# A change to a kernel

A Trainium2 kernel in raw Bass. Each change is traced through the code before it is run; then its result is given, and at the end why.

## The inputs

From the reference program:

~~~python
kernel_name = 'mk_xattn_ffn_d4_seqx_r4_f731e7'
~~~

The reference program's inputs, by name, type and shape:

~~~text
x: float32 [2, 1024, 256]
ctx_1024: float32 [2, 64, 256]
itok_BxS_8_8191: int32 [2, 1024]
itok_BxS2_1_8191: int32 [2, 64]
mask_BxSxS2_if1: int32 [2, 1024, 64]
L0_xattn_w_cq: float32 [256]
L0_xattn_b_cq: float32 []
L0_xattn_w_c: float32 [256]
L0_xattn_b_c: float32 []
L0_xattn_w_q: float32 [256]
L0_xattn_b_q: float32 []
L0_xattn_W_l: float32 [256, 1024]
L0_xattn_b_l: float32 [256]
L0_ffn_wqkv: float32 [2, 256, 1536]
L0_ffn_q_scale: float32 [2, 64]
L0_ffn_k_scale: float32 [2, 64]
L0_ffn_wo: float32 [2, 512, 256]
L0_ffn_ln_g: float32 [2, 256]
L0_ffn_ln_b: float32 [2, 256]
L0_ffn_w1: float32 [2, 256, 1364]
L0_ffn_b1: float32 [2, 1364]
L0_ffn_w2: float32 [2, 682, 256]
L0_ffn_b2: float32 [2, 256]
L1_ffn_w_router: float32 [8, 256]
L1_ffn_w_gate: float32 [512, 256]
L1_ffn_w_down: float32 [8, 256, 512]
L2_xattn_w_q: float32 [256, 256]
L2_xattn_b_q: float32 [256]
L2_xattn_w_k: float32 [256, 256]
L2_xattn_b_k: float32 [256]
L2_xattn_w_v: float32 [256, 256]
L2_xattn_b_v: float32 [256]
L2_xattn_w_o: float32 [256, 256]
L2_xattn_b_o: float32 [256]
L2_ffn_clip_x: float32 [1]
L2_ffn_clip_down: float32 [1]
L2_ffn_w_gate: float32 [704, 256]
L2_ffn_w_up: float32 [704, 256]
L2_ffn_w_down: float32 [256, 704]
L3_xattn_W_q: float32 [256, 256]
L3_xattn_W_k: float32 [256, 256]
L3_xattn_W_v: float32 [256, 256]
L3_xattn_W_o: float32 [256, 256]
L3_ffn_gate_w: float32 [256, 8]
L3_ffn_w1: float32 [8, 256, 512]
L3_ffn_w2: float32 [8, 512, 256]
~~~

## The kernel

This version passes the check below. Parts that the changes do not touch are left out, as marked.

~~~python
from contextlib import ExitStack
import numpy as np
import concourse.bass as bass
from concourse import mybir
ALU = mybir.AluOpType
ACT = mybir.ActivationFunctionType
AX = mybir.AxisListType
F32 = mybir.dt.float32
BF16 = mybir.dt.bfloat16
I32 = mybir.dt.int32
U32 = mybir.dt.uint32
P = 128
# ... lines 13 to 20 left out
class Signal:
    def __init__(self, sem):
        self.sem, self.base, self.per = sem, LIFT, 0
# ... lines 24 to 26 left out
    def at(self, turn, k=1):
        return turn * self.per + (self.base + k)
    def before(self, turn, k=1):
        return turn * self.per + (self.base + k - self.per)
    def close(self, turns=1):
        self.base += self.per * turns
class Chain:
    def __init__(self, sem):
        self.sem = sem
# ... lines 36 to 52 left out
class Signals:
    def __init__(self, new):
        self.ln_var = new("ln_var")
        self.ln_rstd = new("ln_rstd")
# ... lines 57 to 131 left out
        self.cT_kept = new("cT_kept")
# ... lines 133 to 206 left out
def stats_pool(e, p, it, b):
    s, k = e.s, it + b * TILES
    p.wait_ge(s.ln_var.sem, s.ln_var.at(it, b + 1))
    p.tensor_tensor(e.rstd[:, bass.ds(k, 1)], flat(e.mean_var[:, bass.ds(k, 1), 1:2]), e.neg_half[:, 0:1], ALU.pow)\
     .then_inc(s.ln_rstd.sem, 1)
# ... lines 212 to 223 left out
def group_stats_pool(e, p, g):
    s, own = e.s, slice(g * GROUP, (g + 1) * GROUP)
    p.wait_ge(s.ln_var.sem, s.ln_var.at(0, g + 1))
    p.tensor_tensor(e.rstd[:, own], e.mean_var[:, own, 1], e.neg_half[:, 0:GROUP], ALU.pow).then_inc(s.ln_rstd.sem, 1)
# ... lines 228 to 312 left out
    def __init__(self, e, ctx):
        sb = memory(e, ctx, "l0_xattn_in")
        self.w_l = sb("w_l", [P, 8, D])
        self.wcol = sb("wcol", [P, DCH, 3])
        self.b3 = sb("b3", [P, 3])
        self.b_l = sb("b_l", [P, D])
        super().__init__(e, "l0_xattn", ((self.w_l, "L0_W_l"), (self.wcol, "L0_w3"), (self.b3, "L0_b3")))
        self.rows = ((self.b_l, "L0_b_l"),)
        self.all += 16 * len(self.rows)
def prologue(e, following):
# ... lines 323 to 329 stand in the diff
                own = slice(g * GROUP, (g + 1) * GROUP)
# ... lines 331 to 337 stand in the diff
            load_ahead(e, sp, following)
            for to, of in following.rows:
                sp.dma_start(to[:], e.dram[of].broadcast_to((P, D))).then_inc(following.loaded, 16)
        @block.gpsimd
        def _(p):
            chain = e.chain["pool"]
            chain.begin(p)
            chain.link(p.memset(e.neg_half[:], -0.5))
            p.memset(e.ones[:], 1.0)
            for g in range(GROUPS):
# ... lines 348 to 359 left out
    end(1, s.ln_var, s.ln_rstd)
def l0_xattn(e, given, ffn):
    nc, s, d, ps = e.nc, e.s, e.dram, e.ps
    with ExitStack() as ctx:
# ... lines 364 to 375 left out
        uv = sb("uv", [P, 2, 2, D])
        uvT = sb("uvT", [P, 2, 4, P])
        top = sb("top", [P, BATCH])
        gtop = sb("gtop", [BATCH, 1])
        gtop_row = sb("gtop_row", [BATCH, P])
        ngtop = sb("ngtop", [P, BATCH])
        b_att = sb("b_att", [P, ALL_TILES])
        b_att_sum = sb("b_att_sum", [P, BATCH])
        rden = sb("rden", [P, BATCH])
        q2c = sb("q2c", [P, BATCH, DCH])
# ... lines 386 to 392 stand in the diff
            s.prep_psum.each(1)
            @block.tensor
            def _(pe):
                pe.wait_ge(given.loaded, given.all)
                for ch in range(DCH):
                    mm = pe.matmul(ps[0][0:1, 0:BATCH * CTX], wcol[:, ch, 2:3], e.ctxT[:, ch, :, :],
                                   start=ch == 0, stop=ch == DCH - 1)
                mm.then_inc(s.prep_psum.sem, 1)
            @block.vector
            def _(v):
# ... lines 403 to 406 left out
                dve.begin(v)
                dve.link(v.memset(q_bias[:], 0.0))
                dve.link(v.tensor_reduce(b_sum[:], b3[0:1, :], AX.X, ALU.add))
                v.wait_ge(s.prep_psum.sem, s.prep_psum.at(0))
                v.tensor_scalar(q_bias[0:1, :], ps[0][0:1, 0:BATCH * CTX], b_sum[0:1, 0:1], None, ALU.add)
        s.prep_psum.close()
        both = (s.c_kept, s.cT_kept, s.c_ready, s.cT_psum, s.cT_ready, s.scores_psum, s.max_ready, s.probsT_psum, s.probsT_ready,
                s.mix_ready, s.out_psum, s.x_done, s.bias_added)
        each = (s.probs_ready, s.mix_psum, s.mixT_psum, s.mixT_ready)
        begin(1, *both)
# ... lines 417 to 423 stand in the diff
                sp.dma_start(ffn.rot[:], d["rotary"]).then_inc(ffn.rot_loaded, 16)
                load_up(sp, ffn.w1, d["L0_w1"][0:1], ffn.w1_loaded)
            @block.tensor
            def _(pe):
                def transposes(it):
                    pe.wait_ge(s.c_ready.sem, s.c_ready.at(it))
                    pe.wait_ge(s.cT_ready.sem, s.cT_ready.before(it))
                    for b in range(BATCH):
                        for ch in range(DCH):
                            mm = pe.transpose(ps[C_BANK][:, (b * DCH + ch) * P:(b * DCH + ch + 1) * P], e.cs[:, b, ch * P:(ch + 1) * P], e.ident[:])
# ... lines 434 to 493 left out
            def _(act_):
                def copy_c(it):
                    act_.wait_ge(s.cT_psum.sem, s.cT_psum.at(it))
                    act_.wait_ge(s.scores_psum.sem, s.scores_psum.before(it))
                    act_.wait_ge(s.cT_kept.sem, s.cT_kept.before(it))
# ... lines 499 to 532 left out
            def _(v):
# ... lines 534 to 551 left out
                    v.wait_ge(s.mixT_psum.sem, s.mixT_psum.before(it, 2))
                    for b in range(BATCH):
                        v.wait_ge(s.mix_psum.sem, s.mix_psum.at(it, b + 1))
                        u = v.tensor_scalar(uv[:, b, 0, :], ps[MIX + b][:, 0:D], a_rec[:, b:b + 1], None, ALU.mult)
                    dve.link(u)
                    v.wait_ge(s.c_kept.sem, s.c_kept.at(it))
                    v.tensor_tensor(uv[:, :, 1, :], uv[:, :, 0, :], pair_of(c_all[:], it), ALU.mult).then_inc(s.mix_ready.sem, 1)
                def add(it):
                    v.wait_ge(s.out_psum.sem, s.out_psum.at(it))
                    v.wait_ge(s.bias_added.sem, s.bias_added.at(it))
# ... lines 562 to 567 stand in the diff
                    normal(three)
                    maxima(two)
                    mixed(one)
                def step(one, two, three, four):
                    if three is not None:
                        maxima(three)
                    if four is not None:
                        normal(four)
                    if two is not None:
                        mixed(two)
# ... lines 578 to 580 left out
            def _(p):
                with p.Fori(0, TILES) as it:
                    p.wait_ge(s.c_ready.sem, s.c_ready.at(it))
                    p.tensor_copy(pair_of(c_all[:], it), e.cs[:]).then_inc(s.c_kept.sem, 1)
                    p.tensor_tensor(pair_of(e.x[:], it), pair_of(e.x[:], it), b_l[:].unsqueeze(1).broadcast_to((P, BATCH, D)), ALU.add)\
                     .then_inc(s.bias_added.sem, 1)
                    p.wait_ge(s.cT_ready.sem, s.cT_ready.at(it))
                    p.tensor_copy(pair_of(cT_all[:], it), e.cT[:].rearrange("p b c n -> p b (c n)")).then_inc(s.cT_kept.sem, 1)
        end(TILES, *both, *each)
        s.max_ready.each(2)
        for n in (s.allreduce, s.maxima_turned, s.maximum_spread, s.probs_ready, s.mix_ready):
            n.each(1)
# ... lines 593 to 599 stand in the diff
                v.tensor_reduce(top[:], nmax[:].rearrange("p (b t) -> p b t", b=BATCH), AX.X, ALU.min, negate=True)\
                 .then_inc(s.max_ready.sem, 1)
                turned_maximum_dve(e, v, gtop[:], gtop_row[:], BATCH, 2)
                v.tensor_scalar(ngtop[:], ps[2][:, P:P + BATCH], -1.0, None, ALU.mult).then_inc(s.max_ready.sem, 1)
                v.wait_ge(s.sums_psum.sem, s.sums_psum.at(0, 1))
                v.tensor_copy(weighted[:], ps[1][:, 0:D]).then_inc(s.mix_ready.sem, 1)
                dve.link(v.reciprocal(rden[:], ps[0][:, 0:BATCH]))
                v.wait_ge(s.sums_psum.sem, s.sums_psum.at(0, 2))
                for b in range(BATCH):
                    dve.link(v.tensor_scalar(q2c[:, b, :], ps[3 + b][:, 0:DCH], rden[:, b:b + 1], 1.0 / SPREAD, ALU.mult, ALU.mult))
                for b in range(BATCH):
                    for ch in range(DCH):
                        v.scalar_tensor_tensor(w_c[:, b, ch, :], w_l[:, 6 + ch, :], q2c[:, b, ch:ch + 1],
                                               w_l[:, ch, :], ALU.mult, ALU.add)
            @block.scalar
            def _(act_):
                act_.wait_ge(s.max_ready.sem, s.max_ready.at(0, 2))
                for b in range(BATCH):
                    ex = nc.scalar.activation(b_att[:, b * TILES:(b + 1) * TILES], nmax[:, b * TILES:(b + 1) * TILES], ACT.Exp,
                                              bias=ngtop[:, b:b + 1], scale=-1.0, accum_out=b_att_sum[:, b:b + 1])
                ex.then_inc(s.probs_ready.sem, 1)
            @block.tensor
            def _(pe):
                turned_maximum_pe(e, pe, top[:], gtop_row[:], BATCH, 2)
                pe.wait_ge(s.probs_ready.sem, s.probs_ready.at(0))
                pe.matmul(ps[0][:, 0:BATCH], e.ones[:], b_att_sum[:], start=True, stop=True)
                each = ALL_TILES // PARTS_OF_SUM
                for n in range(each):
                    for part in range(PARTS_OF_SUM):
                        k = part * each + n
                        mm = pe.matmul(ps[1][part * SPREAD:(part + 1) * SPREAD, 0:D], b_att[:, k:k + 1].broadcast_to((P, SPREAD)),
                                       c_all[:, k, :], start=n == 0, stop=n == each - 1, skip_group_check=True)
                mm.then_inc(s.sums_psum.sem, 1)
                pe.wait_ge(s.mix_ready.sem, s.mix_ready.at(0))
                for ch in range(DCH):
                    for b in range(BATCH):
                        own = slice(b * P // BATCH, (b + 1) * P // BATCH)
                        mm = pe.matmul(ps[3 + b][:, ch:ch + 1], weighted[own, ch * P:(ch + 1) * P], e.ones[own, 0:1],
                                       start=ch == 0, stop=True, skip_group_check=True)
                mm.then_inc(s.sums_psum.sem, 1)
        for n in (s.allreduce, s.maxima_turned, s.maximum_spread, s.probs_ready, s.sums_psum, s.max_ready, s.mix_ready):
            n.close()
# ... lines 642 to 648 stand in the diff
                    pe.wait_ge(s.ln_var.sem, s.ln_var.at(it - OUT_BANKS))
                    for b in range(BATCH):
                        for ch in range(DCH):
                            mm = pe.matmul(ps[2 + it % OUT_BANKS][:, b * D:(b + 1) * D], cT_all[:, it + b * TILES, ch * P:(ch + 1) * P],
                                           w_c[:, b, ch, :], start=ch == 0, stop=ch == DCH - 1, skip_group_check=True)
                    mm.then_inc(s.out_psum.sem, 1)
            @block.vector
            def _(v):
                dve.begin(v)
                for it in range(TILES):
# ... lines 659 to 670 left out
            def _(p):
# ... lines 672 to 681 left out
                for it in range(TILES):
                    p.wait_ge(s.ln_var.sem, s.ln_var.at(it))
                    p.tensor_tensor(e.rstd[:, it::TILES], e.mean_var[:, it::TILES, 1], e.neg_half[:, 0:BATCH], ALU.pow).then_inc(s.ln_rstd.sem, 1)
        end(TILES, *each)
HEADS, DH = 8, 64
# ... lines 687 to 709 left out
def l0_ffn(e, ffn):
    nc, s, d, ps = e.nc, e.s, e.dram, e.psum
    dve, act, pool = (e.chain[n] for n in ("dve", "act", "pool"))
    with ExitStack() as ctx:
# ... lines 714 to 744 left out
        h2 = sb("h2", [P, BATCH, D])
        h2T = sb("h2T", [P, DCH, BATCH, P])
        gate = sb("gate", [P, FCH, P])
        ff = sb("ff", [P, FCH, P])
        w1_loaded, rot_loaded = ffn.w1_loaded, ffn.rot_loaded
        turns = LAYERS * HALF
        four = (s.ys_ready, s.yT_psum, s.hT_ready, s.qk_psum, s.v_psum, s.sq_ready, s.v_ready, s.ss_ready, s.norm_ready, s.q_norm_ready,
                s.rot_ready, s.qkT_psum, s.qT_ready, s.kT_ready, s.rden_ready, s.rden_wide, s.mixed_psum, s.mix_ready, s.mixT_psum,
                s.mixT_ready, s.out_psum, s.y1_ready, s.shift_psum, s.shift_var, s.shift_rstd, s.h2_ready, s.h2T_psum,
                s.h2T_ready, s.y1b_ready, s.ffn_out, s.y_done)
        begin(4, *four)
        begin(16, s.scores_psum, s.bias_ready, s.probs_ready, s.probsT_psum)
        begin(8, s.pT_act, s.pT_dve)
        begin(4, s.ln_var, s.ln_rstd)
        begin(4 * FPAIRS, s.hid_psum, s.gate_ready, s.ff_ready)
        class Item:
            def __init__(self, layer, i, q, opens=False, closes=False):
                self.opens, self.closes, self.q = opens and q < BATCH, closes, q
                self.layer, self.i, self.turn = layer, i, layer * HALF + i
                self.odd, self.b, self.k = q // 2, q % 2, q + 1
                self.t = i * 2 + self.odd
        Q, K = 0, 1
        Q_T, K_T = 0, 1
        SCORES, RDEN_T, MIXED, OUT, SHIFTED, H2_T = 2, 2, 3, 4, 4, 5
        V, HIDDEN, DOWN, Y_T = 6, (6, 7, 6), 7, 3
        def layers(engine, order, columns, first, step):
# ... lines 771 to 786 left out
                    one, two, three = (Item(layer, i, q, True) for q in range(3))
                    first(one)
                    step(None, None, one, two)
                    step(None, one, two, three)
            with engine.Fori(0, LAYERS - 1) as layer:
                turns_of(layer, False)
                with engine.Fori(HALF - 1, HALF) as i:
                    with engine.Fori(0, 1) as start:
                        turn(layer, i, (layer + 1, start), True)
            with engine.Fori(LAYERS - 1, LAYERS) as layer:
# ... lines 797 to 803 stand in the diff
                    first = layer * HALF
                    sp.wait_ge(s.rot_ready.sem, s.rot_ready.at(first, 0))
                    sp.dma_start(rot[:], d["rotary"]).then_inc(rot_loaded, 16)
                    sp.wait_ge(s.hid_psum.sem, s.hid_psum.at(first, 0))
                    load_up(sp, w1, d["L0_w1"][bass.ds(layer, 1)], w1_loaded)
            @block.gpsimd
            def _(p):
                def rstd_of(i, q):
                    m = Item(LAYERS - 1, i, q)
                    k = m.t + m.b * TILES
                    p.wait_ge(s.ln_var.sem, s.ln_var.at(i, m.k))
                    p.tensor_tensor(e.rstd[:, bass.ds(k, 1)], flat(e.mean_var[:, bass.ds(k, 1), 1:2]), e.neg_half[:, 0:1], ALU.pow)\
                     .then_inc(s.ln_rstd.sem, 1)
# ... lines 817 to 999 left out
            def _(a):
# ... lines 1001 to 1055 left out
                def gates(m, pair):
                    a.wait_ge(s.hid_psum.sem, s.hid_psum.at(m.turn, FPAIRS * (m.k - 1) + pair + 1))
                    a.wait_ge(s.ff_ready.sem, s.ff_ready.at(m.turn, FPAIRS * (m.k - 2) + pair + 1))
                    for j in (2 * pair, 2 * pair + 1):
                        col, of = 2 * DCH + FCH + j, (2 * (j % 2) + 1) * P
                        if j < FCH - 1:
                            g = nc.scalar.activation(gate[:, j, :], ps[:, HIDDEN[pair], of:of + P], ACT.Gelu, bias=cols[:, col:col + 1])
                        else:
                            g = nc.scalar.activation(gate[0:LAST, j, :], ps[GATE_UNITS, HIDDEN[pair], 2 * P:3 * P], ACT.Gelu,
                                                     bias=cols[GATE_UNITS, col:col + 1])
                    g.then_inc(s.gate_ready.sem, 1)
                def load_table(func):
                    act.link(nc.scalar.activation(unused[:], zero, func))
                def first(new):
                    copy_hT(new)
                def step(old, now, new, after):
                    if now:
                        if now.opens and now.q == 0:
                            norm_columns(now)
                        probs(now)
                    if new:
                        squares(new)
                    if now:
                        copy_pT(now)
                    if new:
                        copy_v(new)
                    if now:
# ... lines 1083 to 1097 left out
            def _(v):
# ... lines 1099 to 1217 left out
                    v.wait_ge(s.ffn_out.sem, s.ffn_out.at(m.turn, m.k))
                    v.wait_ge(s.y1b_ready.sem, s.y1b_ready.at(m.turn, m.k))
                    to = e.x if m.closes else y
                    v.tensor_tensor(tile_of(to, m.t, m.b), ps[:, DOWN, 0:D], y1b[:, m.b, :], ALU.add).then_inc(s.y_done.sem, 1)
                def stats_of(i, q):
                    m = Item(LAYERS - 1, i, q)
                    k = m.t + m.b * TILES
                    v.wait_ge(s.y_done.sem, s.y_done.at(m.turn, m.k))
                    dve.link(v.memset(e.bn[:, m.b, :], 0.0))
                    dve.link(v.bn_stats(e.bn[:, m.b, :], tile_of(e.x, m.t, m.b)))
                    dve.link(v.bn_aggr(e.mv[:, m.b, :], e.bn[:, m.b, :]))
                    v.tensor_tensor(flat(e.mean_var[:, bass.ds(k, 1), :]), e.mv[:, m.b, :], e.zero_eps[:], ALU.add).then_inc(s.ln_var.sem, 1)
                def first(new):
                    take_y(new)
                    v.wait_ge(ffn.loaded, ffn.all)
                    for i in range(HALF):
                        v.tensor_copy(mask_even[:, i, :], mask32[:, min(i, 1), :])
                def step(old, now, new, after):
                    if now:
                        maxima(now)
                        copy_pT(now, 0)
                        reciprocals(now)
                        copy_pT(now, 1)
                    if new and new.opens and new.q == 0 and new.closes:
                        tables(new.layer)
                    if new:
# ... lines 1244 to 1275 left out
        end(HALF, s.ln_var, s.ln_rstd)
# ... lines 1277 to 1283 left out
def l1_xattn(e, *following):
    nc, s, ps = e.nc, e.s, e.ps
    dve = e.chain["dve"]
    with ExitStack() as ctx:
        sb = memory(e, ctx, "l1_xattn")
        first_mask = sb("first_mask", [P, CTX])
        mask = sb("causal", [P, TILES, CTX], BF16)
        a = sb("a", [P, BATCH, CTX])
        den = sb("a_den", [P, BATCH])
        rec = sb("a_rec", [P, BATCH])
        nmax = sb("nmax", [P, BATCH])
        aT = sb("aT", [P, P])
# ... lines 1296 to 1302 stand in the diff
                load_ahead(e, sp, *following)
            @block.tensor
            def _(pe):
                pe.wait_ge(s.mask_ready.sem, s.mask_ready.at(0))
                def transposes(it):
                    for b in range(BATCH):
                        transpose_c(e, pe, it, b, b)
                def scores(it):
                    for b in range(BATCH):
                        pe.wait_ge(s.cT_ready.sem, s.cT_ready.at(it, b + 1))
# ... lines 1313 to 1369 left out
            def _(v):
# ... lines 1371 to 1382 left out
                         .then_inc(s.max_ready.sem, 1)
                def reciprocals(it):
                    for b in range(BATCH):
                        v.wait_ge(s.probs_ready.sem, s.probs_ready.at(it, b + 1))
                        v.reciprocal(rec[:, b:b + 1], den[:, b:b + 1]).then_inc(s.mix_ready.sem, 1)
                def add(it):
                    for b in range(BATCH):
                        v.wait_ge(s.mix_ready.sem, s.mix_ready.at(it, b + 1))
                        v.wait_ge(s.mix_psum.sem, s.mix_psum.at(it, b + 1))
                        dve.link(v.scalar_tensor_tensor(tile_of(e.x, it, b), ps[6 + b][:, 0:D], rec[:, b:b + 1],
                                                        tile_of(e.x, it, b), ALU.mult, ALU.add))
                        stats_dve(e, v, it, b)
                def first(new, after):
                    normal(new)
                    normal(after)
                    maxima(new)
                def step(now, new, after):
                    reciprocals(now)
                    if new is not None:
                        maxima(new)
                    if after is not None:
                        normal(after)
                    add(now)
                turns_of_tiles(v, dve, first, step)
            @block.gpsimd
            def _(p):
# ... lines 1409 to 1455 left out
def route(e, ctx, stage, given, plan, n_tiles, w_gate=None, spare=None):
# ... lines 1457 to 1498 left out
    if not dropping:
        filled = sb("filled", [P, E8, ALL_TILES])
        ends = sb("ends", [P, 2, E8])
        base = sb("base", [P, E8])
        past = sb("past", [P, n_tiles, E8])
        expert_f = sb("expert_f", [P, n_tiles])
    LOGITS, SUMS, PLACES, HIDDEN = 2, 3, 4, 5
    HBANKS = 3
    table_rows = plan.table.rearrange("(t p) d -> p t d", p=P)
    begin(ALL_TILES, s.c_ready, s.hidden_psum, s.hidden_ready)
# ... lines 1509 to 1515 stand in the diff
                sp.wait_ge(s.ones_set.sem, s.ones_set.at(0))
                for g in range(GROUPS):
                    sp.dma_start(plan.in_pairs[:, g * ITEMS // GROUPS:(g + 1) * ITEMS // GROUPS, :],
                                 rows[:, ALL_TILES:ALL_TILES + ITEMS // (2 * GROUPS), :].rearrange("p t (a d) -> p (t a) d", d=D))\
                      .then_inc(plan.cleared, 16)
                for g in range(PAIRS):
                    sp.wait_ge(s.hidden_ready.sem, s.hidden_ready.at(0, 2 * g + 2))
                    sp.dma_start(table_rows[:, 2 * g:2 * g + 2, :], rows[:, 2 * g:2 * g + 2, :]).then_inc(plan.table_kept, 16)
            else:
                for g in range(PAIRS):
# ... lines 1526 to 1590 left out
        def _(v):
            dve.begin(v)
            v.wait_ge(s.ln_rstd.sem, s.ln_rstd.base)
# ... lines 1594 to 1651 left out
            else:
                dve.link(v.tensor_tensor(filled[:], count.unsqueeze(2).broadcast_to((P, E8, ALL_TILES)),
                                         const[:, of_p][:, 0:ALL_TILES].unsqueeze(1).broadcast_to((P, E8, ALL_TILES)), ALU.is_gt))
                dve.link(v.tensor_reduce(base[:], filled[:], AX.X, ALU.add))
                dve.link(v.tensor_copy(ends[:, 0, :], base[:]))
# ... lines 1657 to 1661 left out
                dve.link(v.tensor_tensor(base[:], ends[:, at, :], base[:], ALU.subtract))
                dve.link(v.tensor_scalar(base[:], base[:], float(P), None, ALU.mult))
                dve.link(v.tensor_tensor(rank[:], rank[:], base[:].unsqueeze(1).broadcast_to((P, ALL_TILES, E8)), ALU.add))
# ... lines 1665 to 1821 left out
            cp = v.tensor_copy(ffn.d_row[:], ps[self.BANK + 1][:, 0:D])
        cp.then_inc(s.up_w_ready.sem, 1)
def shared_hidden_experts(e, ctx, stage, plan, w_down, quantiser):
    nc, s, ps = e.nc, e.s, e.ps
    n_tiles, rows, pairs = DROPPING_TILES, plan.rows, plan.pairs
    hT = memory(e, ctx, stage)("hT", [P, 2, MCH, P])
    gathered = [e.dma_sem(f"{stage}_gathered{t}") for t in range(n_tiles)]
    scattered = e.dma_sem(f"{stage}_scattered")
    OUT = 3
    SCALED_FROM, CLIPPED_FROM, TURNED_FROM = 1, 4, 11
# ... lines 1832 to 1838 stand in the diff
            def gather(t):
                p.indirect_dma_start(rows[:, t, :], None, plan.table, bass.IndirectOffsetOnAxis(ap=plan.token[:, t:t + 1], axis=0))\
                 .then_inc(gathered[t], 16)
            p.wait_ge(plan.table_kept, 16 * PAIRS)
            p.wait_ge(plan.cleared, 16 * GROUPS)
            for t in range(HIDDEN_AHEAD):
                gather(t)
            for t in range(n_tiles):
                if t + HIDDEN_AHEAD < n_tiles:
                    gather(t + HIDDEN_AHEAD)
# ... lines 1849 to 1900 left out
def own_experts(e, ctx, stage, plan, n_tiles, up_weight, down_weight):
# ... lines 1902 to 1905 left out
    c_all, rows, pairs, expert_of, token, to_pair = plan.c_all, plan.rows, plan.pairs, plan.expert_of, plan.token, plan.to_pair
    row = sb("row", [P, WIDTH, D])
    rowT = sb("rowT", [P, WIDTH, DCH, P])
    upT = sb("upT", [P, WIDTH, MCH, P])
    y = sb("y", [P, WIDTH, D])
    per = DCH * MOE_HID // D
    up_w = c_all[:, 0:WIDTH * per, :].rearrange("p (j a) d -> p j (a d)", j=WIDTH)
    gathered = [e.dma_sem(f"{stage}_gathered{j}") for j in range(WIDTH)]
    scattered = [e.dma_sem(f"{stage}_scattered{j}") for j in range(WIDTH)]
    three = (s.row_copied, s.rowT_psum, s.rowT_ready, s.up_psum, s.upT_ready, s.down_psum, s.y_copied, s.up_w_ready, s.y_free)
# ... lines 1916 to 1922 stand in the diff
                p.indirect_dma_start(rows[:, t, :], None, plan.table, bass.IndirectOffsetOnAxis(ap=token[:, t:t + 1], axis=0))\
                 .then_inc(gathered[t % WIDTH], 16)
            def gather_behind(t):
                turn, j = divmod(t, WIDTH)
                if t + WIDTH < n_tiles:
                    p.wait_ge(s.row_copied.sem, s.row_copied.at(turn, j + 1))
                    gather(t + WIDTH)
            def landed(t):
                p.wait_ge(scattered[t % WIDTH], 16 * (t // WIDTH + 1))
                p.sem_inc(s.y_free.sem, 1)
# ... lines 1933 to 2025 left out
                    copy_weights(after)
            v.wait_ge(plan.table_kept, 16 * PAIRS)
            pipeline(v, dve, turns, WIDTH, Slots, first, step)
    end(turns, *three)
def experts_return(e, stage, plan, back, with_stats):
    nc, s = e.nc, e.s
    dve, pool = e.chain["dve"], e.chain["pool"]
    returned = [e.dma_sem(f"{stage}_returned{t}") for t in range(TILES)]
    begin(1, s.x_done)
    if with_stats:
# ... lines 2036 to 2042 stand in the diff
                sp.dma_start(back.rearrange("p (b t c) d -> p b t (c d)", b=BATCH, c=CHOICES)[:, :, t, :],
                             plan.in_pairs.rearrange("p (b t c) d -> p b t (c d)", b=BATCH, c=CHOICES)[:, :, t, :]).then_inc(returned[t], 16)
            if not with_stats:
                for t in range(TILES):
                    sp.wait_ge(s.x_done.sem, s.x_done.at(t))
                    sp.dma_start(by_batch(e.out)[:, :, t, :], by_batch(e.x[:])[:, :, t, :]).then_inc(e.stored, 16)
                sp.wait_ge(e.stored, TILES * 16)
        @block.gpsimd
        def _(p):
            def first_choice(t):
# ... lines 2053 to 2055 left out
            def rstd(g):
# ... lines 2057 to 2060 left out
                p.tensor_tensor(by_batch(e.rstd[:].unsqueeze(2))[:, :, two, 0], var, e.neg_half[:, 0:2 * BATCH].rearrange("p (b t) -> p b t", b=BATCH),
                                ALU.pow).then_inc(s.ln_rstd.sem, 1)
# ... lines 2063 to 2102 left out
    if with_stats:
        end(TILES, s.ln_var, s.gate_ready, s.bias_added)
        end(TILES // 2, s.ln_rstd)
# ... lines 2106 to 2120 left out
    def __init__(self, e, ctx, name, biased, before=None):
# ... lines 2122 to 2141 left out
def cross_attention(e, name, biased, sink, given, *following):
    nc, s, ps = e.nc, e.s, e.ps
    dve, pool = e.chain["dve"], e.chain["pool"]
    with ExitStack() as ctx:
# ... lines 2146 to 2176 left out
            of_slope = nc.dram_tensor("slope_parts", (PARTS, BH, CTX), BF16).ap()
            of_key = nc.dram_tensor("key_parts", (PARTS, BH, CTX), BF16).ap()
            parts_stored, rows_loaded = e.dma_sem("parts_stored"), e.dma_sem("rows_loaded")
        once = (s.prep_ready, s.norm_ready, s.kT_ready, s.v_ready) + (() if biased else (s.ones_set,))
        two = (s.c_ready, s.cT_psum, s.cT_ready, s.scores_psum, s.max_ready, s.probs_ready, s.rden_ready, s.scaled, s.probsT_psum, s.probsT_ready,
               s.mixT_psum, s.mixT_ready, s.out_psum, s.x_done, s.ln_var, s.ln_rstd,
               s.q_psum, s.q_ready) + ((s.bias_added,) if biased else ())
        begin(1, *once)
        begin(2, s.prep_psum, *two)
        CQ, MO, SCORES, PROBS_T, KEYS, VALUES = 0, 1, 2, 6, 6, 7
# ... lines 2187 to 2193 stand in the diff
                if not biased:
                    sp.wait_ge(s.prep_ready.sem, s.prep_ready.at(0))
                    for to, of in ((of_query, query_parts), (of_slope, slope_parts), (of_key, key_parts)):
                        sp.dma_start(to.rearrange("i r n -> r i n"), of[:]).then_inc(parts_stored, 16)
                    sp.wait_ge(s.ones_set.sem, s.ones_set.at(0))
                    sp.wait_ge(parts_stored, 3 * 16)
                    for at in (0, P // 2):
                        for j in range(PARTS):
                            own = slice(at + PARTS * j, at + PARTS * (j + 1))
                            sp.dma_start(query_rows[own].rearrange("i t p -> i (t p)"), of_query.rearrange("i t p -> i (t p)"))\
# ... lines 2204 to 2319 left out
                    act_.wait_ge(s.out_psum.sem, s.out_psum.before(m.it, m.k))
                    nc.scalar.copy(flat(oT[:, m.b, :, :]), ps[MO][:, 0:D]).then_inc(s.mixT_ready.sem, 1)
                def step(behind):
                    behind(exp, 3)
                    behind(copy_probsT, 4)
                    behind(copy_c, 1)
                    behind(copy_oT, 4)
                    behind(normal, 0)
                    behind(copy_qT, 1)
                each_tile(step)
            @block.vector
            def _(v):
                dve.begin(v)
                v.scalar_tensor_tensor(less_mean[:], e.mean_var[:, :, 0], -1.0, e.rstd[:], ALU.mult, ALU.mult).then_inc(s.norm_ready.sem, 1)
                if not biased:
                    def in_parts(parts, of, left):
                        for i in range(PARTS):
                            dve.link(v.tensor_copy(parts[:, i, :], of))
                            if i < PARTS - 1:
                                dve.link(v.tensor_tensor(left, of, parts[:, i, :], ALU.subtract))
                                of = left
                    v.wait_ge(given.loaded, given.all)
                    dve.link(v.tensor_copy(pos_f[0:ALL_TILES, :], query_pos[:]))
                    in_parts(query_parts, pos_f[0:ALL_TILES, :], rest[0:ALL_TILES, :])
                    dve.link(v.tensor_scalar(slope_f[:], slopes[:].broadcast_to((BH, CTX)), -1.0, None, ALU.mult))
                    in_parts(slope_parts, slope_f[:], rest[:, 0:CTX])
# ... lines 2346 to 2416 left out
            def _(p):
# ... lines 2418 to 2429 left out
                def rstd(m):
# ... lines 2431 to 2433 left out
                    p.tensor_tensor(e.rstd[:, k:k + 1], e.mean_var[:, k, 1:2], e.neg_half[:, 0:1], ALU.pow).then_inc(s.ln_rstd.sem, 1)
# ... lines 2435 to 2446 left out
def l2_ffn(e, ffn, *following):
# ... lines 2448 to 2450 left out
    with ExitStack() as ctx:
# ... lines 2452 to 2455 left out
        all_one = sb("all_one", [1, 1])
        all_row = sb("all_row", [1, P])
        xs = sb("xs", [P, 2])
        hmax = sb("hmax", [P, TILES])
        c_all = sb("c_all", [P, ALL_TILES, D])
        h = sb("h", [P, QCH, ALL_TILES, P])
        gsc = sb("gsc", [P, 2, QCH])
        x_magic = w_gu[:, 0:2 * BATCH, :].rearrange("p (n b) d -> p n b d", b=BATCH)
        quantised = sb("quantised", [P, 4 * QCH * P], BF16)
        xq = quantised[:, 0:2 * BATCH * D].rearrange("p (n b d) -> p n b d", n=2, b=BATCH)
# ... lines 2466 to 2472 stand in the diff
            @block.tensor
            def _(pe):
                turned_maximum_pe(e, pe, one[:], all_row[:], 1, 0)
            @block.vector
            def _(v):
                dve.begin(v)
                for k in range(ALL_TILES):
                    c = v.tensor_scalar(c_all[:, k, :], e.x[:, k, :], e.mean_var[:, k, 0:1], e.rstd[:, k:k + 1], ALU.subtract, ALU.mult)
                dve.link(c)
                dve.link(v.tensor_reduce(amax[:], c_all[:], AX.X, ALU.max, apply_absolute_value=True))
                v.tensor_reduce(one[:], amax[:], AX.X, ALU.max).then_inc(s.max_ready.sem, 1)
                turned_maximum_dve(e, v, all_one[:], all_row[:], 1, 0)
                dve.link(v.tensor_scalar(xs[:, 0:1], ps[0][:, P:P + 1], sig[:, 0:1], None, ALU.mult))
                v.reciprocal(xs[:, 1:2], xs[:, 0:1])
                v.tensor_scalar(flat(gsc[:]), gu_scale[:], xs[:, 0:1], None, ALU.mult)
            @block.gpsimd
            def _(p):
                p.memset(h[:, QCH - 1, :, :], 0.0)
        end(1, s.max_ready, s.maxima_turned, s.maximum_spread, s.allreduce)
        class Pair:
            def __init__(self, at, n):
                self.it, self.slot, self.turn, self.k = at * 2 + n, n, at, n + 1
            def of(self, buf):
                return buf.rearrange("p (b t) n -> p b t n", b=BATCH)[:, :, bass.ds(self.it, 1), :].rearrange("p b t n -> p b (t n)")
        def pairs(engine, order, first, step):
            pipeline(engine, order, TILES // 2, 2, Pair, first, step)
# ... lines 2499 to 2505 stand in the diff
                    pe.wait_ge(s.c_ready.sem, s.c_ready.at(m.turn, m.k))
                    pe.wait_ge(s.cT_ready.sem, s.cT_ready.before(m.turn, m.k))
                    for b in range(BATCH):
                        for ch in range(DCH):
                            mm = pe.matmul(ps[m.slot][:, (b * DCH + ch) * P:(b * DCH + ch + 1) * P], xq[:, m.slot, b, ch * P:(ch + 1) * P],
                                           e.ident_bf[:], start=(b, ch) == (0, 0), stop=True, skip_group_check=True)
                    mm.then_inc(s.cT_psum.sem, 1)
                def hidden(m):
                    pe.wait_ge(s.cT_ready.sem, s.cT_ready.at(m.turn, m.k))
                    for j in range(QCH):
# ... lines 2516 to 2581 left out
            def _(p):
                def rounded(m):
                    p.wait_ge(s.clipped.sem, s.clipped.at(m.turn, m.k))
                    p.wait_ge(s.cT_psum.sem, s.cT_psum.before(m.turn, m.k))
                    p.tensor_tensor(xq[:, m.slot, :, :], x_magic[:, m.slot, :, :], magic[:].unsqueeze(2).broadcast_to((P, BATCH, D)), ALU.subtract).then_inc(s.c_ready.sem, 1)
                def first(new, after):
                    rounded(new)
                    rounded(after)
                def step(now, new, after):
                    if after:
                        rounded(after)
# ... lines 2593 to 2599 stand in the diff
                v.tensor_reduce(one[:], hmax[:], AX.X, ALU.max).then_inc(s.max_ready.sem, 1)
                turned_maximum_dve(e, v, all_one[:], all_row[:], 1, 0)
                dve.link(v.tensor_scalar(xs[:, 0:1], ps[0][:, P:P + 1], sig[:, 1:2], None, ALU.mult))
                v.reciprocal(xs[:, 1:2], xs[:, 0:1])
                v.tensor_scalar(d_row[:], d_row[:], xs[:, 0:1], None, ALU.mult)
            @block.tensor
            def _(pe):
                turned_maximum_pe(e, pe, one[:], all_row[:], 1, 0)
        end(1, s.max_ready, s.maxima_turned, s.maximum_spread, s.allreduce)
        FOUR = 4
        h_magic = w_gu[:, 0:FOUR * QCH // 2, :].rearrange("p (s j) d -> p s (j d)", s=FOUR).rearrange("p s (j n) -> p s j n", n=P)
        hq = quantised[:].rearrange("p (s j n) -> p s j n", s=FOUR, n=P)
        out = c_all[:, 0:FOUR, :]
        class Quarter:
            def __init__(self, turn, n):
                self.turn, self.slot, self.k = turn, n, n + 1
                self.it, self.b = turn * (FOUR // BATCH) + n // BATCH, n % BATCH
        def quarters(engine, order, first, step):
# ... lines 2618 to 2624 stand in the diff
                    act_.wait_ge(s.hidden_ready.sem, s.hidden_ready.before(m.turn, m.k))
                    nc.scalar.activation(h_magic[:, m.slot, :, :], h[:, :, bass.ds(m.it + m.b * TILES, 1), :].rearrange("p j t n -> p j (t n)"),
                                         ACT.Identity, scale=xs[:, 1:2], bias=magic[:, 0:1]).then_inc(s.scaled.sem, 1)
                def rounded(m):
                    act_.wait_ge(s.clipped.sem, s.clipped.at(m.turn, m.k))
                    act_.wait_ge(s.out_psum.sem, s.out_psum.before(m.turn, m.k))
                    nc.scalar.activation(hq[:, m.slot, :, :], h_magic[:, m.slot, :, :], ACT.Identity, bias=less_magic[:, 0:1])\
                      .then_inc(s.hidden_ready.sem, 1)
                def first(one, two, three):
                    scale(one)
# ... lines 2635 to 2679 left out
            def _(p):
                with p.Fori(0, ALL_TILES // FOUR) as turn:
                    for n in range(FOUR):
# ... lines 2683 to 2685 left out
                        p.tensor_tensor(e.rstd[:, bass.ds(k, 1)], flat(e.mean_var[:, bass.ds(k, 1), 1:2]), e.neg_half[:, 0:1], ALU.pow)\
                         .then_inc(s.ln_rstd.sem, 1)
# ... lines 2688 to 2700 left out
def rotary():
# ... lines 2702 to 2705 left out
    base = (half + one(0.4 * DH)) / one(1.4 * DH)
    scale = base[None] ** ((t - SEQ // 2) / one(P // 2))[:, None]
# ... lines 2708 to 2742 left out
    own, before, none = np.where(k <= q, 0, MASKED), np.where(k >= q, 0, MASKED), np.full((P, P), MASKED)
# ... lines 2744 to 2786 left out
~~~

## The check

Each version is built for the chip and then run in the instruction-level simulator with its race detector on. The run must end, and the outputs must be finite and agree with the reference within bounds. A version can fail by a data race, a semaphore race, a deadlock, NaN or inf, wrong values, a read of memory that it has not written, or a refusal by the build. The simulator fills memory that was never written with NaN and refuses most reads of bytes that still belong to an earlier tile.

## Change 1, to the kernel above

~~~diff
--- before.py
+++ after.py
@@ -323,7 +323,7 @@
     nc, s, d = e.nc, e.s, e.dram
     begin(GROUPS, s.ln_var, s.ln_rstd)
     x_loaded = [e.dma_sem(f"x_loaded{g}") for g in range(GROUPS)]
-    with nc.Block() as block:
+    with nc.Block(no_gpsimd_drain=True) as block:
         @block.sync
         def _(sp):
             for g in range(GROUPS):
@@ -331,7 +331,7 @@
                 sp.dma_start(e.x[:, own, :], d["x"][:, own, :]).then_inc(x_loaded[g], 16)
             for one in e.signals:
                 sp.sem_inc(one.sem, LIFT)
-    with nc.Block() as block:
+    with nc.Block(no_gpsimd_drain=True) as block:
         @block.sync
         def _(sp):
             load(e, sp, (e.ident, "ident"), (e.ctxT, "ctxT"), (e.ctxT2, "ctxT2"), (e.ctx_tok, "ctx_tok"))
@@ -386,7 +386,7 @@
         weighted = sb("weighted", [P, D])
         w_c = sb("w_c", [P, BATCH, DCH, D])
         dve, act, pool = (e.chain[n] for n in ("dve", "act", "pool"))
-        with nc.Block() as block:
+        with nc.Block(no_gpsimd_drain=True) as block:
             @block.sync
             def _(sp):
                 load_ahead(e, sp, ffn)
@@ -417,7 +417,7 @@
         begin(2, *each)
         C_BANK, SCORES, MIX, MIX_T, OUT, PROBS_T = 0, 1, 2, 4, 6, 7
         pair_of = lambda buf, it: buf.rearrange("p (b t) n -> p b t n", b=BATCH)[:, :, bass.ds(it, 1), :].rearrange("p b t n -> p b (t n)")
-        with nc.Block() as block:
+        with nc.Block(no_gpsimd_drain=True) as block:
             @block.sync
             def _(sp):
                 sp.dma_start(ffn.last_gates[GATE_UNITS, :, :], d["L0_cols"][0:LAST]).then_inc(ffn.gates_loaded, 16)
@@ -562,6 +562,7 @@
                     x = pair_of(e.x[:], it)
                     v.tensor_tensor(x, ps[OUT].rearrange("p (b n) -> p b n", b=BATCH), x, ALU.add).then_inc(s.x_done.sem, 1)
                 def first(one, two, three):
+                    v.wait_ge(s.ln_rstd.sem, s.ln_rstd.base)
                     normal(one)
                     normal(two)
                     maxima(one)
@@ -593,7 +594,7 @@
         s.sums_psum.each(2)
         SPREAD = 32
         PARTS_OF_SUM = P // SPREAD
-        with nc.Block() as block:
+        with nc.Block(no_gpsimd_drain=True) as block:
             @block.vector
             def _(v):
                 dve.begin(v)
@@ -642,7 +643,7 @@
         each = (s.out_psum, s.ln_var, s.ln_rstd)
         begin(1, *each)
         OUT_BANKS = 4
-        with nc.Block() as block:
+        with nc.Block(no_gpsimd_drain=True) as block:
             @block.tensor
             def _(pe):
                 for it in range(TILES):
@@ -797,7 +798,7 @@
                 turns_of(layer, True)
                 with engine.Fori(HALF - 1, HALF) as i:
                     turn(layer, i, None, closes=True)
-        with nc.Block() as block:
+        with nc.Block(no_gpsimd_drain=True) as block:
             @block.sync
             def _(sp):
                 with sp.Fori(1, LAYERS) as layer:
@@ -1296,7 +1297,7 @@
         two = (s.c_ready, s.cT_psum, s.cT_ready, s.scores_psum, s.max_ready, s.probs_ready, s.mix_psum, s.mix_ready, s.ln_var, s.ln_rstd)
         begin(2, *two)
         begin(1, s.probsT_psum, s.probsT_ready, s.mask_ready)
-        with nc.Block() as block:
+        with nc.Block(no_gpsimd_drain=True) as block:
             @block.sync
             def _(sp):
                 load(e, sp, (first_mask, "causal"))
@@ -1509,7 +1510,7 @@
     begin(PAIRS, s.cT_psum, s.cT_ready)
     begin(1, s.ones_set, s.logits_psum, s.max_ready, s.probs_ready, s.routed, s.sums_psum, s.prep_psum)
     begin(2, s.placed)
-    with nc.Block() as block:
+    with nc.Block(no_gpsimd_drain=True) as block:
         @block.sync
         def _(sp):
             if dropping:
@@ -1832,7 +1833,7 @@
     dve = e.chain["dve"]
     begin(1, s.rowT_psum, s.rowT_ready, s.down_psum, s.y_copied)
     quantiser.begin()
-    with nc.Block() as block:
+    with nc.Block(no_gpsimd_drain=True) as block:
         @block.gpsimd
         def _(p):
             quantiser.constants(p)
@@ -1916,7 +1917,7 @@
     begin(WIDTH, *three)
     def expert(engine, m):
         return engine.value_load(expert_of[0:1, bass.ds(m.turn * WIDTH + m.j, 1)], min_val=0, max_val=EXPERTS - 1)
-    with nc.Block() as block:
+    with nc.Block(no_gpsimd_drain=True) as block:
         @block.gpsimd
         def _(p):
             def gather(t):
@@ -2036,7 +2037,7 @@
         begin(1, s.ln_var, s.ln_rstd, s.gate_ready, s.bias_added)
     by_batch = lambda a: a.rearrange("p (b t) d -> p b t d", b=BATCH)
     of_choice = lambda t, c: back.rearrange("p (b t c) d -> p b t c d", b=BATCH, c=CHOICES)[:, :, t, c, :]
-    with nc.Block() as block:
+    with nc.Block(no_gpsimd_drain=True) as block:
         @block.sync
         def _(sp):
             for t in range(TILES):
@@ -2187,7 +2188,7 @@
         def each_tile(step):
             for n in range(ALL_TILES + AHEAD):
                 step(lambda op, behind: op(Tile((n - behind) // BATCH, (n - behind) % BATCH)) if 0 <= n - behind < ALL_TILES else None)
-        with nc.Block() as block:
+        with nc.Block(no_gpsimd_drain=True) as block:
             @block.sync
             def _(sp):
                 load_ahead(e, sp, *following)
@@ -2466,7 +2467,7 @@
         xqT = quantised[:, 2 * BATCH * D:4 * BATCH * D].rearrange("p (n b c t) -> p n b c t", n=2, b=BATCH, c=DCH)
         gate = w_gu[:, 2 * BATCH:2 * BATCH + QCH, :]
         begin(1, s.max_ready, s.maxima_turned, s.maximum_spread, s.allreduce)
-        with nc.Block() as block:
+        with nc.Block(no_gpsimd_drain=True) as block:
             @block.sync
             def _(sp):
                 load_ahead(e, sp, *following)
@@ -2499,7 +2500,7 @@
         two = (s.scaled, s.clipped, s.c_ready, s.cT_psum, s.cT_ready, s.h_max)
         begin(2, *two)
         begin(2 * QCH, s.hidden_psum, s.gate_done, s.hidden_ready)
-        with nc.Block() as block:
+        with nc.Block(no_gpsimd_drain=True) as block:
             @block.tensor
             def _(pe):
                 def transposes(m):
@@ -2593,7 +2594,7 @@
                 pairs(p, e.chain["pool"], first, step)
         end(TILES // 2, *two, s.hidden_psum, s.gate_done, s.hidden_ready)
         begin(1, s.max_ready, s.maxima_turned, s.maximum_spread, s.allreduce)
-        with nc.Block() as block:
+        with nc.Block(no_gpsimd_drain=True) as block:
             @block.vector
             def _(v):
                 dve.begin(v)
@@ -2618,7 +2619,7 @@
             pipeline(engine, order, ALL_TILES // FOUR, FOUR, Quarter, first, step, depth=4)
         four = (s.scaled, s.clipped, s.hidden_ready, s.out_psum, s.ln_var, s.ln_rstd)
         begin(FOUR, *four)
-        with nc.Block() as block:
+        with nc.Block(no_gpsimd_drain=True) as block:
             @block.scalar
             def _(act_):
                 def scale(m):
~~~

### Trace

1. The diff, in order.
 - Prologue: both Blocks gain `no_gpsimd_drain=True`. Pool work there is `e.neg_half`, `e.ones`, `e.rstd`.
 - `l0_xattn` prep block and main block: the same flag. Pool work in the main block is `c_all`, `e.x` and `cT_all`.
 - `first` in the main vector body gains `v.wait_ge(s.ln_rstd.sem, s.ln_rstd.base)`.
 - `l0_xattn` maximum block and output block: the flag. Pool writes `e.rstd` in the output block.
 - `l0_ffn`, `l1_xattn`, `route`, `shared_hidden_experts`, `own_experts`, `experts_return`, `cross_attention`: the flag.
 - `l2_ffn`: the flag on four blocks. No buffer, bank or shape changes.

2. What leaves with the drain. The Trainium skill (PSUM, engine vs sequencer instructions) says that an increment on a sequencer-only instruction can fire while the engine work before it is in flight, and that a drain waits until the engine is idle. A block end without the Pool drain therefore orders sequencers, but not the last Pool writes. Each Pool write read in a later block needs a semaphore carried by that instruction or by a later Pool engine instruction, or a Pool drain behind it before a block end.

3. Prologue to `l0_xattn`. Pool writes `e.rstd[:, own]` with `.then_inc(s.ln_rstd.sem, 1)`, GROUPS times, then `end(1, s.ln_var, s.ln_rstd)`. Question: does the new wait reach the last increment? `begin(GROUPS, ...)` gives per = GROUPS; if `end(1)` closes one turn, base becomes LIFT + GROUPS. The signal was lifted by LIFT and raised GROUPS times, so the wait is met exactly after the last `pow`. It stands before `normal(one)`, and no hang follows. If the main block reopened ln_rstd, its base would matter, but `both` and `each` do not hold it. This boundary closes for the vector reader.

4. `e.ones` has no increment: `p.memset(e.ones[:], 1.0)`. It stands before the group `pow` instructions on Pool. The skill calls the Pool queue FIFO per Q7 core, and an instruction completes when all eight cores signal, so the last `pow` completion covers each core's share of the memset. The vector passes that value before main-block work, and PE reads `e.ones` only two blocks later. Closed.

5. `q_bias` prep block: it has printed PE and vector readers of DMA and vector data only. Nothing from Pool is printed. Closed.

6. Main block to the later `l0_xattn` blocks, `c_all`. The vector runs `v.wait_ge(s.c_kept.sem, s.c_kept.at(it))` for every tile, so with it = TILES-1 the last copy is observed. PE reads of `c_all[:, k, :]` in the maximum block follow the vector through the barrier. Closed.

7. Same block, `cT_all`. Pool's last instruction is `p.tensor_copy(pair_of(cT_all[:], it), ...)` with `.then_inc(s.cT_kept.sem, 1)`. The printed waiter is `act_.wait_ge(s.cT_kept.sem, s.cT_kept.before(it))`. For it = 0 it is free; for it = 1 it covers copy 0; for it = TILES-1 it covers copy TILES-2. Copy TILES-1 has no printed waiter. The maximum block names no cT_kept and has no Pool body.

8. The reader of that copy is in the output block: `cT_all[:, it + b * TILES, ...]`, after only `pe.wait_ge(s.ln_var.sem, s.ln_var.at(it - OUT_BANKS))`. For it = 0 the columns are old and observed. For it = TILES-1 the columns are TILES-1 and 2*TILES-1, those of the unobserved copy. ln_var comes from the vector; a path back to Pool could exist through left-out lines, such as the unprinted vector and Pool lines of that block or the unprinted PE, scalar and vector lines of the main block. On the printed lines the pair is open.

9. `route` opens its vector body with `v.wait_ge(s.ln_rstd.sem, s.ln_rstd.base)`. By the arithmetic of step 3 this closes the preceding `e.rstd` boundary.

10. `cross_attention`. The vector body starts with `dve.begin(v)` and `v.scalar_tensor_tensor(less_mean[:], e.mean_var[:, :, 0], -1.0, e.rstd[:], ...)`. Question: is the last `e.rstd` write of an earlier `experts_return` waited on? That Pool write ends in `.then_inc(s.ln_rstd.sem, 1)`, and no ln_rstd wait is printed between it and this read. The body of `begin` is left out; it takes only the engine, so it shows no ln_rstd target.

11. `l2_ffn`. The first vector body runs `dve.begin(v)` and at once `v.tensor_scalar(c_all[:, k, :], e.x[:, k, :], e.mean_var[:, k, 0:1], e.rstd[:, k:k + 1], ...)`. The `cross_attention` Pool body writes `e.rstd[:, k:k + 1]` per tile with an ln_rstd increment. The last tile's value is read here after a block end with no Pool drain, and again no wait stands in front. The added wait of step 3 exists for this very shape of access, yet is added once only.

12. DMA crossings. `plan.table_kept`, `plan.cleared` and `gathered` are DMA semaphores with explicit waits. `p.memset(h[:, QCH - 1, :, :], 0.0)` carries no increment and is used in later blocks, but `rounded` on Pool increments c_ready behind it, so those readers are covered once they follow that value.

13. Weighing. No value, shape or space changes, and the new wait has its count. The Pool writes of `e.rstd` before `less_mean` and before the first `l2_ffn` loop, and the last `cT_all` copy, have lost the only ordering the printed lines show. The first in program order is `cT_all`; the `e.rstd` pairs are the plainest. The remaining doubt is whether left-out lines observe those increments or the block end still orders Pool. The forecast is two unordered accesses to SBUF, found by the race detector.

Verdict before the run: it fails with a data race (chance of passing: 39 in 100).

### Result

The version failed with a data race.

~~~text
RaceCondition: Single-core race (core 0)
READ(l0_xattn_cT_all) without proper synchronization with prior op WRITE(l0_xattn_cT_all) which is Pool instruction #35, but this READ is only synchronized with Pool instructions through #34.
Prior Instruction I-918 :  PL TensorCopy out=[dt.float32@l0_xattn_cT_all_set:R[Pool_tmp_919][[4096, 128], [2048, 2], [1, 256]]] in=[dt.float32@cT_set:[[512, 128], [1, 512]]]  update:S[cT_kept]++1
Current Instruction I-1056 :  PE Matmult wait:S[ln_var]>=24 out=[dt.float32@banks_set+2560:[[4096, 128], [1, 256]]] in=[dt.float32@l0_xattn_w_c_set:[[1024, 128], [1, 256]], dt.float32@l0_xattn_cT_all_set+1792:[[4096, 128], [1, 128]]] start_tensor_calc=True stop_tensor_calc=False tile_size=(128, 128) tile_position=(0, 0) 
~~~

## Trying a fix

Steps 7 and 8 found this. Write I-918, Pool #35, is the last `cT_all` copy; PE's I-1056 reads offset 1792, tile 7, after `ln_var` >= 24, synchronized only through #34. PE needs the final `cT_kept` count. Steps 10 and 11 show the like for `e.rstd`; likely `l1_xattn` too.

~~~diff
--- before.py
+++ after.py
@@ -647,4 +647,5 @@
             @block.tensor
             def _(pe):
+                pe.wait_ge(s.cT_kept.sem, s.cT_kept.base)
                 for it in range(TILES):
                     pe.wait_ge(s.ln_var.sem, s.ln_var.at(it - OUT_BANKS))
@@ -1395,4 +1396,5 @@
                         stats_dve(e, v, it, b)
                 def first(new, after):
+                    v.wait_ge(s.ln_rstd.sem, s.ln_rstd.base)
                     normal(new)
                     normal(after)
@@ -2332,4 +2334,5 @@
             def _(v):
                 dve.begin(v)
+                v.wait_ge(s.ln_rstd.sem, s.ln_rstd.base)
                 v.scalar_tensor_tensor(less_mean[:], e.mean_var[:, :, 0], -1.0, e.rstd[:], ALU.mult, ALU.mult).then_inc(s.norm_ready.sem, 1)
                 if not biased:
@@ -2478,4 +2481,5 @@
             def _(v):
                 dve.begin(v)
+                v.wait_ge(s.ln_rstd.sem, s.ln_rstd.base)
                 for k in range(ALL_TILES):
                     c = v.tensor_scalar(c_all[:, k, :], e.x[:, k, :], e.mean_var[:, k, 0:1], e.rstd[:, k:k + 1], ALU.subtract, ALU.mult)
~~~

After `end(TILES, *both, *each)`, `s.cT_kept.base` counts every copy, including Pool #35, so the PE wait closes the reported pair and adds no buffer. The three `ln_rstd` waits use closed bases, which should already be reached. The risk is a left-out Pool write in `route`, the expert stages or `l0_ffn` that also relied on the drain and was hidden by this race. A pass is more likely than not. Chance of passing: 77 in 100.

The patched version failed with a data race.

~~~text
RaceCondition: Single-core race (core 0)
READ(rstd) without proper synchronization with prior op WRITE(rstd) which is Pool instruction #44, but this READ is only synchronized with Pool instructions through #35.
Prior Instruction I-1157 :  PL TensorTensor wait:S[ln_var]>=21 out=[dt.float32@rstd_set:[[16, 128], [8, 2]]] in=[dt.float32@mean_var_set+1:[[32, 128], [16, 2]], dt.float32@neg_half_set:[[16, 128], [1, 2]]] op=AluOpType.pow  update:S[ln_rstd]++1
[cut]
~~~

### A second try, on top of the first

The first fault is gone: the `cT_all` race no longer shows, and one that it hid does. The prior write I-1157, Pool #44, is the output block's `pow` for it = 0: its output starts at 0 with step 8, and it waits `ln_var` >= 21. The reader knows Pool only through #35, the last `cT_all` copy. The message is cut before the read, so its place is unknown; likely it is in `l0_ffn`, past the block end whose Pool drain the change removed. No printed line of the output block waits for `ln_rstd`. A repair must observe all TILES increments before that end. A wait on PE after its last matmul does so, and the block end passes it to whichever engine reads, even before any `first`.

~~~diff
--- before.py
+++ after.py
@@ -655,4 +655,5 @@
                                            w_c[:, b, ch, :], start=ch == 0, stop=ch == DCH - 1, skip_group_check=True)
                     mm.then_inc(s.out_psum.sem, 1)
+                pe.wait_ge(s.ln_rstd.sem, s.ln_rstd.at(TILES - 1))
             @block.vector
             def _(v):
~~~

Each tile raises `ln_rstd` once, so `at(TILES - 1)` is met by the last `pow`. PE waits only after its last `out_psum` increment, which that `pow` needs, so no cycle forms. Every earlier Pool instruction of the block is covered too. The risk is a further Pool write in the left-out lines of later stages that leaned on the drain. A pass is somewhat more likely than a failure. Chance of passing: 73 in 100.

The patched version passed the check.

The run confirms that the PE wait for the last `ln_rstd` increment closes the second race in the simulator; the patched version was not run on a chip. The patch cures the fault. Its price is that PE cannot leave the output block before the last `pow`. The second try is too strict where it says that a repair must observe the increments before that end: a wait for the closed `ln_rstd` base in the reading block, before the read, would order the pair as well. The reader's place in `l0_ffn` was guessed from left-out lines, as was the need for a wait in `l1_xattn`. No run tested the three `e.rstd` waits alone, so their need is not proven.

## Why change 1 failed

The deciding rule comes from the messages: a reader must be synchronized with the writing instruction itself or with a later Pool engine instruction or drain, and an earlier Pool instruction does not stand in for it. The Trainium skill's PSUM page explains it: a sequencer-only signal is not completion, while a drain is. Before the change, the Pool drain at each block end protected both crossings. That order is missing on a chip too. Whether the copy could still be in flight after a whole intervening block is not run.

The second fault has the same rule across another block end: when no engine observes a block's Pool increments, the barrier has no Pool completion to hand on. One engine's wait for the last increment, before the block ends, gives it to every later reader.

The trace in hindsight. The forecast of the trace was right, by the reported cause. Steps 7 and 8 decided it.

Step 4's "PE reads `e.ones` only two blocks later" does not fit the printed read, which is in the third block after the prologue, after the preparation and main blocks. Its conclusion stands. Step 5 is loose in "DMA and vector data only": the vector there also reads `ps[0]`, which PE wrote. Nothing from Pool is read, so its conclusion stands too.

Step 8 left open a path through left-out lines; the result shows none reaching the last copy. Step 3 rested on the unprinted bodies of `begin` and `end`.

The trace did not follow `e.rstd` from the output block into the stages behind it, where the second race showed. Steps 10 and 11 named further `e.rstd` pairs. The patched version waits before both reads; likely they were open too, but no run stopped at either.

To carry over. When a block loses its Pool drain, take the last write of each Pool-written buffer and find a wait that covers its increment, or that of a later Pool engine instruction or drain, before a later block reads the buffer; a wait of the form `before(it)` leaves the last trip uncovered. Do this at every block end, since the first race reported can hide the next.
